# A change to a kernel

A Trainium2 kernel in raw Bass. Each change is traced through the code before it is run; then its result is given, and at the end why.

## The inputs

From the reference program:

~~~python
kernel_name = 'mk_vit_tower_d1_tok_img768_r4_3ce28e'
~~~

The reference program's inputs, by name, type and shape:

~~~text
x: float32 [64, 3, 64, 64]
L0_tok_gamma: float32 [3840]
L0_tok_beta: float32 [3840]
L0_tok_W: float32 [3840, 192]
L0_tok_b: float32 [192]
L0_attn_W_qkv: float32 [192, 576]
L0_attn_b_qkv: float32 [576]
L0_attn_W_proj: float32 [192, 192]
L0_attn_b_proj: float32 [192]
L0_attn_W_gp: float32 [192, 49]
L0_attn_alpha: float32 []
L0_ffn_v_w: float32 [192]
L0_ffn_v_b: float32 []
L0_ffn_gate_w: float32 [192, 8]
L0_ffn_gate_b: float32 [8]
L0_ffn_w1: float32 [8, 192, 768]
L0_ffn_b1: float32 [8, 768]
L0_ffn_w2: float32 [8, 768, 192]
L0_ffn_b2: float32 [8, 192]
L0_ffn_out_w: float32 [2, 192]
L0_ffn_out_b: float32 [192]
L0_ffn_bk_scale: float32 [192]
~~~

## The kernel

This version passes the check below. Parts that the changes do not touch are left out, as marked.

~~~python
from contextlib import ExitStack
import concourse.bass as bass
from concourse import mybir
F32 = mybir.dt.float32
F32R = mybir.dt.float32r
BF16 = mybir.dt.bfloat16
I32 = mybir.dt.int32
U32 = mybir.dt.uint32
ACT = mybir.ActivationFunctionType
ALU = mybir.AluOpType
AX = mybir.AxisListType
P = 128
IMAGES, PLACES, D = 64, 16, 192
TOKENS = IMAGES * PLACES
TILES = TOKENS // P
HALF = TILES // 2
SPLIT = 2
HT = HALF * P
LO = 128
HI = D - LO
SHIFTS = 5
FEATURES = 3840
CHUNKS = 8
INNER = 6
ORDER = (0, 6, 1, 7, 2, 3, 4, 5)
# ... lines 26 to 32 stand in the diff
VG = D + GROUPS
VGE = VG + VG % 2
E, F = 8, 768
FC = F // P
FH = F // 2
TOP = 2
BLOCKS = (TOP * TOKENS - E) // P + E
EVEN = BLOCKS + BLOCKS % 2
BCOLS = EVEN + 2
FAR = 2 * TOP * TOKENS
PAIRS = E // 2
BR = E
# ... lines 45 to 58 left out
C_PART = C_TILE + TOP * TILES
C_OFF = C_PART + 1
C_ALL = C_OFF + P
def tower(nc, pixels, mult_w, edge_w, gammas_betas, tok_b, wqkv, wpg, b_proj, alpha, gate, w1, bias1, w2, b2, spec_w, bk,
          consts, out):
    hn2_rows = nc.dram_tensor("hn2_rows", (TOKENS, D), F32, kind="Internal").ap()
    with ExitStack() as ctx:
# ... lines 66 to 69 left out
        bank = [ctx.enter_context(nc.psum_tensor(f"bank{i}", [P, 512], F32)) for i in range(5, 8)]
        psT = ctx.enter_context(nc.psum_tensor("psT", [P, 4, 512], F32))
        psE = ctx.enter_context(nc.psum_tensor("psE", [P, 512], F32))
        b0, b1, b2k, b3 = (psT[:, i, :] for i in range(4))
        b4 = psE[:, :]
        b5, b6, b7 = (t[:, :] for t in bank)
        cst = sb("cst", [P, C_ALL])
        sizes = [2 * TOKENS, TOKENS, 2 * D, CHUNKS * (D + 1), D, P, 840]
        with ExitStack() as lent:
            X = lent.enter_context(nc.sbuf_tensor("X", [P, CHUNKS, TOKENS], F32))
            early = lent.enter_context(nc.sbuf_tensor("early", [P, sum(sizes)], F32))
            tah, tal, tbb, tbh = (lent.enter_context(nc.sbuf_tensor(n, [P, TOKENS], F32R))
# ... lines 82 to 84 left out
        with ExitStack() as lent:
            gah, gal, gbb, gbl = (lent.enter_context(nc.sbuf_tensor(n, [P, VGE], F32R))
                                  for n in ("gah", "gal", "gbb", "gbl"))
# ... lines 88 to 93 stand in the diff
        sqsum = part[1]
        We = part[2].rearrange("p (a n) -> p a n", a=2)[0:EDGE]
        weff = part[3].rearrange("p (a n) -> p a n", a=CHUNKS)
        bacc = part[4]
        one = part[5]
        gb = sb("gb", [P, (2 * SHIFTS + 1) * CHUNKS])
        gam, bet = (gb[:, i * CHUNKS * SHIFTS:(i + 1) * CHUNKS * SHIFTS].rearrange("p (c s) -> p c s", c=CHUNKS)
                    for i in range(2))
        mult = gb[:, 2 * CHUNKS * SHIFTS:]
        tokb = sb("tokb", [P, D])
        g_sb = sb("g_sb", [P, D])
        bw_sb = sb("bw_sb", [P, D])
# ... lines 106 to 118 left out
        sd = sb("sd", [P, TILES])
        warm = sb("warm", [P, 1])
# ... lines 121 to 129 stand in the diff
        wpb = sb("wpb", [HI, VG])
        wvTa = sb("wvTa", [P, D + 1])
# ... lines 132 to 135 left out
        qk = sb("qk", [P, 4, TOKENS])
        q0, k0, q1, k1 = qk[:, 0], qk[:, 1], qk[0:HI, 2], qk[0:HI, 3]
        hg = qk[:, 0, 0:F]
        hT = qk[:, 1, 0:F].rearrange("p (c n) -> p c n", n=P)
# ... lines 140 to 147 left out
        Wt = attn[:, 0:INNER * SHIFTS * D].rearrange("p (a s n) -> p a s n", a=INNER, s=SHIFTS)
# ... lines 149 to 168 left out
        before = sb("before", [P, E * TILES])
# ... lines 170 to 177 left out
        JH, JB = TOP * TILES * P // 2, TOP * TILES * BCOLS
        ohoff = shared[:, 0:JH].bitcast(BF16).rearrange("p (r n) -> p r n", n=P)
# ... lines 180 to 183 left out
        wtab = shared[:, JH + JB:JH + JB + 3 * JB // 2].bitcast(BF16).rearrange("p (r a n) -> p r a n", a=3, n=BCOLS)
# ... lines 185 to 193 left out
        nblk = sb("nblk", [1, 4], I32)
# ... lines 195 to 213 left out
        ysb = (g_sb, bw_sb, *(hn[:, i, :] for i in range(4)))
        gate_ps = (b2k, b3)
        o_ps = ((b2k, b3), (b6, b5))
        vg = psT[:, 2:4, :].rearrange("p a (b n) -> p a b n", b=2)
        ident = cst[:, C_ID:C_ID + P]
        diag = cst[:, C_DIAG:C_DIAG + P]
        ones = cst[:, C_ONE:C_ONE + P]
# ... lines 221 to 227 stand in the diff
            a_ge pe_hgT v_hgT pe_y v_y d_scatter pe_base v_out v_gidx
            p_pass v_sq p_done d_lo p_b1 v_xl t_col p_clear a_q1 p_q1 a_g1 p_g1 a_t v_t v_cw
            p_cw pe_wtab v_wslot d_base p_tabr v_gid v_gwm a_vps a_g a_hi v_blk a_tabr a_top v_top a_hn
            v_nmr v_hnb v_var a_sd v_off pe_sc p_lo p_grow""".split()
        S = {n: sem(n) for n in names}
        d_x = [sem(f"d_x{c}") for c in range(CHUNKS)]
        d_wa = [sem(f"d_wa{i}") for i in range(PAIRS)]
        d_wb = [sem(f"d_wb{i}") for i in range(PAIRS)]
        d_w = [sem(f"d_w{c}") for c in range(CHUNKS)]
        block = ctx.enter_context(nc.Block())
        @block.sync
        def _(sp):
            sp.dma_start(gb[:, :], gammas_betas).then_inc(S["s_gb"], 16)
            for c in ORDER:
                k = CROWS[c]
                if c < INNER:
                    sp.dma_start(Wt[:, c, :, :], mult_w[c]).then_inc(d_w[c], 16)
                else:
                    sp.dma_start(We[:, c - INNER, :], edge_w[c - INNER]).then_inc(d_w[c], 16)
                sp.dma_start(X[0:k, c, :], pixels[c, 0:k, :]).then_inc(d_x[c], 16)
            sp.dma_start(cst[:, :], consts).then_inc(S["s_cst"], 16)
            sp.dma_start(tokb[:, :], tok_b.partition_broadcast(P)).then_inc(S["s_tokb"], 16)
            sp.dma_start(wqa[:, :], wqkv[0:LO]).then_inc(S["s_qkv"], 16)
            sp.dma_start(wqb[:, :], wqkv[LO:]).then_inc(S["s_qkv"], 16)
            sp.dma_start(wpa[:, :], wpg[0:LO]).then_inc(S["s_wp"], 16)
            sp.dma_start(wpb[:, :], wpg[LO:]).then_inc(S["s_wp"], 16)
            sp.dma_start(bpr[:, :], b_proj.partition_broadcast(P)).then_inc(S["s_bpr"], 16)
            sp.dma_start(sig[:, 0:1], alpha.partition_broadcast(P)).then_inc(S["s_alpha"], 16)
            sp.dma_start(wgate[:, :], gate[0:LO]).then_inc(S["s_gate"], 16)
            sp.dma_start(wgateb[:, :], gate[LO:]).then_inc(S["s_gate"], 16)
            sp.dma_start(last_w[0:E, :], b2).then_inc(S["s_sw"], 16)
# ... lines 259 to 265 stand in the diff
                for i in range(2):
                    sp.dma_start(w1p[i * HI:(i + 1) * HI, pair, BL, :],
                                 w1[pair, LO:D, :].rearrange("e p f -> p e f")).then_inc(d_wb[g], 16)
# ... lines 269 to 274 stand in the diff
            sp.wait_ge(S["pe_o"], 2)
            sp.wait_ge(S["p_hb"], 2)
            for e in range(E):
                sp.dma_start(w2s[:, e * FC:(e + 1) * FC, :],
                             w2[e].rearrange("(p c) d -> p c d", c=FC)).then_inc(S["s_w2"], 16)
            sp.wait_ge(S["p_ones"], 4)
            sp.wait_ge(S["v_feat"], 1)
            for r in range(2):
                sp.dma_start(rows_last[E + r:E + r + 1, :].rearrange("r (b n) -> r b n", n=PLACES),
                             z[:, r, :]).then_inc(S["d_feat"], 16)
            for f in range(2):
                sp.wait_ge(S["v_out"], 2 * f + 2)
                sp.dma_start(out[f * HT:(f + 1) * HT].rearrange("(t p) d -> p t d", p=P),
                             hb[:, half[f], :]).then_inc(S["d_base"], 16)
            sp.wait_ge(S["d_base"], 32)
        @block.gpsimd
        def _(pool):
            pool.memset(hnTb[HI:HI + 1, :], 1.0).then_inc(S["p_ones"], 1)
# ... lines 293 to 301 left out
            def low_parts(src_a, src_b, ah, al, bb, bl, high, done):
                pool.wait_ge(S[high], 4)
                pool.tensor_tensor(al, src_a, ah.bitcast(F32), ALU.subtract).then_inc(S[done], 1)
                pool.wait_ge(S[done], 1)
                pool.tensor_tensor(bl[0:HI], src_b[0:HI], bb[0:HI].bitcast(F32), ALU.subtract).then_inc(S[done], 1)
                pool.wait_ge(S[done], 2)
                pool.tensor_tensor(bl[96:97], src_b[HI:HI + 1], bl[HI:HI + 1].bitcast(F32),
                                   ALU.subtract).then_inc(S[done], 1)
                pool.wait_ge(S[done], 3)
            low_parts(wqa[:, 0:2 * D], wqb[:, 0:2 * D], qah[:, :], qal[:, :], qbb[:, :], qbl[:, :], "a_q1", "p_q1")
            def low_of_pair(g, low, rows):
# ... lines 313 to 323 stand in the diff
            for i, g in enumerate((gah, gal, gbb, gbl)):
                pool.memset(g[:, VG:VGE].bitcast(F32), 0.0).then_inc(S["p_clear"], 1)
# ... lines 326 to 330 left out
            pool.wait_ge(S["v_h"], 2)
            pool.wait_ge(S["v_hnb"], 2)
            for f in range(2):
                pool.tensor_tensor(hb[:, half[f], :], h[:, half[f], :],
                                   bpr[:, :].unsqueeze(1).broadcast_to([P, HALF, D]),
                                   ALU.add).then_inc(S["p_hb"], 1)
            pool.wait_ge(S["p_hb"], 2)
            for e in THIN_POOL:
# ... lines 339 to 344 stand in the diff
            low_of_pair(1, BL, HI)
            low_of_pair(2, BL, HI)
            for i, b in enumerate((b1h, b1l)):
                pool.dma_start(w1p[HI + i:HI + i + 1, :, BL, :], b.bitcast(F32)).then_inc(S["d_bias"], 16)
# ... lines 349 to 351 left out
            done = [0]
            def grown(ins):
                done[0] += 1
                ins.then_inc(S["p_grow"], 1)
                pool.wait_ge(S["p_grow"], done[0])
# ... lines 357 to 370 left out
            pool.tensor_tensor(tabr[:, :, 1, :], ohblk[:, :, :],
                               cst[:, C_TILE:C_TILE + TOP * TILES].unsqueeze(2).broadcast_to([P, TOP * TILES, BCOLS]),
                               ALU.mult).then_inc(S["p_tabr"], 1)
# ... lines 374 to 381 stand in the diff
            def gather(b, parity, index, copied):
                pool.wait_ge(S["pe_xT"], b - 1)
# ... lines 384 to 388 left out
            def scatter(b, index, rows, earlier):
# ... lines 390 to 394 left out
                pool.indirect_dma_start(out, bass.IndirectOffsetOnAxis(index, 0), rows[:, :], None,
                                        bounds_check=last_row, oob_is_err=False, compute_op=ALU.add
                                        ).then_inc(S["d_scatter"], 16)
# ... lines 398 to 403 stand in the diff
            pool.wait_ge(S["p_cw"], 1)
            pool.tensor_tensor(cwr[:, 0, :], weight, cwb[:, 0, :], ALU.subtract).then_inc(S["p_cw"], 1)
            pool.wait_ge(S["p_cw"], 2)
            pool.tensor_copy(cwb[:, 1, :], cwr[:, 0, :]).then_inc(S["p_cw"], 1)
            pool.wait_ge(S["p_cw"], 3)
            pool.tensor_tensor(cwr[:, 1, :], cwr[:, 0, :], cwb[:, 1, :], ALU.subtract).then_inc(S["p_cw"], 1)
            pool.wait_ge(S["p_cw"], 4)
# ... lines 411 to 416 stand in the diff
                                   ALU.mult).then_inc(S["p_cw"], 1)
                pool.wait_ge(S["p_cw"], 6 + i)
# ... lines 419 to 426 left out
            with pool.Fori(0, inner) as i:
# ... lines 428 to 431 left out
            gather(inner * 2 + 10, 0, cur[:, 0:1], inner * 2 + 1)
            for k in range(4):
                scatter(inner * 2 + 6 + k, cur[:, 2 + k % 2:3 + k % 2], ysb[k % 2], inner * 32 + 96 + 16 * k)
            pool.wait_ge(S["d_scatter"], inner * 32 + 160)
# ... lines 436 to 442 stand in the diff
                k = CROWS[c]
                act.activation(Xsq[0:k, i % 2, :], X[0:k, c, :], ACT.Square).then_inc(S["a_sq"], 1)
            def high_parts(src_a, src_b, ah, bb, bl, done):
                act.activation(ah, src_a, ACT.Copy).then_inc(S[done], 1)
                act.activation(bb[0:HI], src_b[0:HI], ACT.Copy).then_inc(S[done], 1)
                act.activation(bb[HI:P], src_b[0:HI], ACT.Copy).then_inc(S[done], 1)
                act.activation(bl[HI:HI + 1], src_b[HI:HI + 1], ACT.Copy).then_inc(S[done], 1)
# ... lines 450 to 459 stand in the diff
            def norm_rows(src, f):
                for t in range(f * HALF + SPLIT, (f + 1) * HALF):
                    act.activation(hn[:, t, :], src[:, t, :], ACT.Identity, bias=nmr[:, t:t + 1],
                                   scale=rstd[:, t:t + 1]).then_inc(S["a_hn"], 1)
# ... lines 464 to 472 left out
            act.activation(wvTa[:, :], b4[:, 0:D + 1], ACT.Copy).then_inc(S["a_wvT"], 1)
            act.activation(wvTb[:, :], b4[0:HI, 256:256 + D + 1], ACT.Copy).then_inc(S["a_wvT"], 1)
            def mixed_weights():
                act.wait_ge(S["pe_wg"], 1)
                act.activation(wga[:, :], b4[:, 0:VG], ACT.Copy).then_inc(S["a_wg"], 1)
                act.activation(wgb[:, :], b4[0:HI + 1, 256:256 + VG], ACT.Copy).then_inc(S["a_wg"], 1)
# ... lines 479 to 481 left out
            def high_rows(f, bank_a):
                act.wait_ge(S["pe_hT"], 2 * f + 1)
                act.activation(tah[:, cols[f]], bank_a, ACT.Copy).then_inc(S["a_t"], 1)
                act.wait_ge(S["pe_hT"], 2 * f + 2)
                act.activation(tbb[0:HI, cols[f]], b6[0:HI, :], ACT.Copy).then_inc(S["a_t"], 1)
                act.wait_ge(S["a_t"], 3 * f + 2)
                act.activation(tbh[0:HI, cols[f]], tbb[0:HI, cols[f]].bitcast(F32), ACT.Copy).then_inc(S["a_t"], 1)
# ... lines 489 to 498 left out
            act.wait_ge(S["v_h"], 2)
# ... lines 500 to 519 left out
            def share_values(f):
                act.wait_ge(S["a_vp"], f + 1)
                act.activation(vps[:, half[f], :], vp[:, half[f], :], ACT.Copy,
                               scale=sig[:, 3:4]).then_inc(S["a_vps"], 1)
# ... lines 524 to 526 left out
            def take_weights(f):
                act.wait_ge(S["pe_AT"], f + 1)
                act.activation(AT[:, half[f], :].rearrange("p t n -> p (t n)"), (b0, b1)[f],
                               ACT.Copy).then_inc(S["a_AT"], 1)
# ... lines 531 to 537 left out
            act.activation(sig[:, 1:2], sig[:, 0:1], ACT.Exp, scale=-1.0).then_inc(S["a_sig"], 1)
# ... lines 539 to 545 left out
            act.wait_ge(S["p_hb"], 2)
# ... lines 547 to 559 left out
            for f in range(2):
# ... lines 561 to 564 left out
                act.wait_ge(S["a_hn"], (f + 3) * (HALF - SPLIT))
                act.dma_start(hn2_rows[f * HT:(f + 1) * HT].rearrange("(t p) d -> p t d", p=P),
# ... lines 567 to 573 stand in the diff
            act.activation(slope[0:IMAGES, :], b4[0:IMAGES, 0:PLACES], ACT.Copy).then_inc(S["a_vT"], 1)
            act.activation(slope[IMAGES:P, ::-1], b4[0:IMAGES, 0:PLACES], ACT.Copy).then_inc(S["a_vT"], 1)
# ... lines 576 to 580 left out
            act.activation(tabr[:, :, 0, :], ohblk[:, :, :], ACT.Copy,
                           scale=cst[:, C_PART:C_PART + 1]).then_inc(S["a_tabr"], 1)
            for i in range(OFF_ACT):
                r = TOP * TILES - OFF_ACT + i
                act.activation(offsq[:, i, :], cst[:, C_OFF:C_OFF + P], ACT.Square, bias=slotf[:, r:r + 1],
                               scale=-1.0).then_inc(S["a_off"], 1)
            for i in range(OFF_ACT):
                r = TOP * TILES - OFF_ACT + i
                act.wait_ge(S["a_off"], OFF_ACT + i)
                act.activation(ohoff[:, r, :], offsq[:, i, :], ACT.Relu, bias=cst[:, C_ONE:C_ONE + 1],
                               scale=-1.0).then_inc(S["a_off"], 1)
            act.wait_ge(S["p_ones"], 4)
            for f in range(2):
                act.wait_ge(S["pe_combT"], f + 1)
                act.activation(rows_last[0:E, cols[f]], (b5, b6)[f][0:E, :], ACT.Copy).then_inc(S["a_combT"], 1)
            act.wait_ge(S["v_emap"], 1)
            n = act.value_load(nblk[0:1, 0:1], min_val=TOP * TOKENS // P, max_val=EVEN)
            def high_x(b):
                act.activation(xan[:, :], b7[:, 0:P], ACT.Copy, scale=-1.0).then_inc(S["a_xh"], 1)
                act.activation(xbb[0:HI, :], b7[0:HI, P:2 * P], ACT.Copy, scale=-1.0).then_inc(S["a_xh"], 1)
                act.wait_ge(S["a_xh"], b * 4 + 2)
                act.activation(xah[:, :], xan[:, :].bitcast(F32), ACT.Copy, scale=-1.0).then_inc(S["a_xh"], 1)
                act.activation(xbh[0:HI, :], xbb[0:HI, :].bitcast(F32), ACT.Copy, scale=-1.0).then_inc(S["a_xh"], 1)
# ... lines 604 to 626 left out
        def _(dve):
            count = [0]
            def link(ins):
                count[0] += 1
                ins.then_inc(S["v_chain"], 1)
                dve.wait_ge(S["v_chain"], count[0])
            dve.memset(one[:, :], 1.0).then_inc(S["v_one"], 1)
            link(dve.memset(sqsum[:, :], 0.0))
# ... lines 635 to 648 stand in the diff
                                         ALU.add).then_inc(S["v_acc"], 1)
            def sum_squares(i):
                k = CROWS[ORDER[i]]
                dve.wait_ge(S["a_sq"], i + 1)
                dve.wait_ge(S["v_sq"], i + 1)
                dve.scalar_tensor_tensor(sqsum[0:k], Xsq[0:k, i % 2, :], mult[0:k, ORDER[i]:ORDER[i] + 1], sqsum[0:k],
                                         ALU.mult, ALU.add).then_inc(S["v_sq"], 1)
            link(dve.memset(bacc[:, :], 0.0))
            made = added = 0
# ... lines 658 to 673 stand in the diff
                    sum_squares(n - 1)
            sum_squares(CHUNKS - 1)
            dve.wait_ge(S["s_cst"], 16)
            dve.tensor_copy(offb[:, :], cst[:, C_OFF:C_OFF + P]).then_inc(S["v_off"], 1)
# ... lines 678 to 683 stand in the diff
            link(dve.tensor_scalar(st[:, 0, :].rearrange("p (a b) -> p a b", b=2), tview[:, :, :, D], -1.0 / FEATURES,
                                   None, ALU.mult))
            link(dve.tensor_tensor(st[:, 1, :], st[:, 0, :], st[:, 0, :], ALU.mult))
            link(dve.scalar_tensor_tensor(st[:, 2, :], b4[:, 0:TILES], 1.0 / FEATURES, st[:, 1, :],
                                          ALU.mult, ALU.subtract))
            dve.tensor_scalar(st[:, 5, :], st[:, 2, :], EPS, None, ALU.add).then_inc(S["v_var"], 1)
# ... lines 690 to 698 stand in the diff
                                                   ALU.mult, ALU.add)
                link(ins)
                for t in range(f * HALF, (f + 1) * HALF):
                    ins = dve.scalar_tensor_tensor(h[:, t, :], tv[t][:, 0:D], st[:, 3, t:t + 1], ttmp[:, t, :],
                                                   ALU.mult, ALU.add)
# ... lines 704 to 710 stand in the diff
                for t in range(f * HALF, (f + 1) * HALF):
                    ins = dve.bn_stats(bn6[:, t, :], src[:, t, :])
                link(ins)
                for t in range(f * HALF, (f + 1) * HALF):
                    ins = dve.bn_aggr(mv[:, t, :], bn6[:, t, :])
                link(ins)
                dve.tensor_scalar(var[:, half[f]], mv[:, half[f], 1], EPS, None, ALU.add).then_inc(S["v_var"], 1)
                if between:
                    between()
# ... lines 720 to 724 left out
                for t in range(f * HALF, f * HALF + SPLIT):
                    ins = dve.tensor_scalar(hn[:, t, :], src[:, t, :], mv[:, t, 0:1], rstd[:, t:t + 1],
                                            ALU.subtract, ALU.mult)
                ins.then_inc(S["v_hnb"], 1)
            def low_rows(f, bank_a):
                dve.wait_ge(S["a_t"], 3 * f + 2)
                dve.tensor_tensor(tal[:, cols[f]], bank_a, tah[:, cols[f]].bitcast(F32), ALU.subtract)
                dve.tensor_tensor(tbb[HI:P, cols[f]], b6[0:HI, :], tbb[0:HI, cols[f]].bitcast(F32),
                                  ALU.subtract).then_inc(S["v_t"], 1)
# ... lines 734 to 738 left out
            def low_heads(f):
                dve.wait_ge(S["pe_qk"], 3 * f + 3)
                dve.tensor_copy(q1[:, cols[f]], b5[0:HI, :])
                dve.tensor_copy(k1[:, cols[f]], b5[HI:P, :]).then_inc(S["v_qk"], 1)
            def groups_less_max(f):
                dve.wait_ge(S["a_gelu"], f + 1)
                g = gw[:, half[f], :]
                link(dve.tensor_reduce(gred[:, 0, half[f]], g, AX.X, ALU.max))
                dve.tensor_tensor(g, g, gred[:, 0, half[f]].unsqueeze(2).broadcast_to([P, HALF, GROUPS]),
                                  ALU.subtract).then_inc(S["v_gsub"], 1)
# ... lines 749 to 805 left out
            for f in range(2):
                dve.wait_ge(S["pe_o"], f + 1)
                dve.wait_ge(S["p_hb"], f + 1)
                for i in range(2):
                    hv = hb[:, f * HALF + 2 * i:f * HALF + 2 * i + 2, :]
                    ins = dve.tensor_tensor(hv, o_ps[f][i].rearrange("p (b n) -> p b n", b=2)[:, :, 0:D], hv, ALU.add)
# ... lines 812 to 819 left out
            for t in range(TILES):
                ins = dve.max(m8[:, t, :], gv[:, t // HALF, t % HALF, 0:E])
# ... lines 822 to 827 left out
            for t in range(TILES):
                ins = dve.max_index(i8[:, t, :], m8[:, t, :], gv[:, t // HALF, t % HALF, 0:E])
            link(ins)
            for j in range(TOP):
                ins = dve.tensor_tensor(oh[:, j], i8[:, :, j].unsqueeze(2).broadcast_to([P, TILES, E]),
# ... lines 833 to 836 left out
            dve.tensor_tensor(lg[:, :, :].rearrange("p (f t) e -> p f t e", f=2), gv[:, :, :, 0:E],
                              by(m8[:, :, 0]).unsqueeze(3).broadcast_to([P, 2, HALF, E]),
                              ALU.subtract).then_inc(S["v_lsub"], 1)
            dve.tensor_tensor(best[:, :, :], m8[:, :, 0:TOP].rearrange("p t j -> p j t"),
                              m8[:, :, 0].unsqueeze(1).broadcast_to([P, TOP, TILES]),
                              ALU.subtract).then_inc(S["v_top"], 1)
# ... lines 843 to 855 left out
            link(dve.tensor_tensor(blk[:, 2, :], blk[:, 1, :], blk[:, 0, :], ALU.subtract))
            link(dve.scalar_tensor_tensor(slot[:, :, :], blk[:, 2, :].unsqueeze(2).broadcast_to([P, E, TILES]),
                                          float(P), rank[:, :, :], ALU.mult, ALU.add))
            for j in range(TOP):
                ins = dve.tensor_tensor(ohp[:, j], oh[:, j], slot[:, :, :].rearrange("p e t -> p t e"), ALU.mult)
            link(ins)
            with nc.allow_low_precision("whole numbers below 4096"):
                link(dve.tensor_reduce(sloti[:, 0, :], ohp[:, :, :, :].rearrange("p j t e -> p (j t) e"), AX.X,
                                       ALU.add))
            dve.tensor_scalar(sloti[:, 2, :], sloti[:, 0, :], -P, None, ALU.bitwise_and)
# ... lines 866 to 871 stand in the diff
            dve.sem_inc(S["v_blk"], 1)
            for r in range(JT - OFF_ACT):
                dve.tensor_scalar(ohoff[:, r, :], offb[:, :], slotf[:, r:r + 1], None,
                                  ALU.is_equal).then_inc(S["v_tabr"], 1)
            link(dve.tensor_tensor(emt[:, :, :],
                                   cst[0:1, C_BLK:C_BLK + BCOLS].unsqueeze(2).broadcast_to([1, BCOLS, E - 1]),
                                   blk[0:1, 1, 0:E - 1].unsqueeze(1).broadcast_to([1, BCOLS, E - 1]), ALU.is_ge))
            link(dve.tensor_scalar(nblk[:, 2:3], blk[0:1, 1, E - 1:E], 1.0, None, ALU.add))
            dve.tensor_reduce(emtf[:, :], emt[:, :, :], AX.X, ALU.add)
            link(dve.tensor_scalar(nblk[:, 0:1], nblk[:, 2:3], -2, None, ALU.bitwise_and))
# ... lines 882 to 889 left out
            dve.tensor_scalar(gid[:, :], gidr[:, :], TOKENS - 1, None, ALU.bitwise_and).then_inc(S["v_gid"], 1)
# ... lines 891 to 903 left out
            for j in range(TOP):
                ins = dve.tensor_tensor(combt[:, j], oh[:, j], cw[:, j, :].unsqueeze(2).broadcast_to([P, TILES, E]),
                                        ALU.mult)
            link(ins)
            dve.tensor_tensor(comb[:, :, :], combt[:, 0], combt[:, 1], ALU.add).then_inc(S["v_comb"], 1)
            dve.wait_ge(S["p_grow"], 3 + 2 * ON_POOL)
            def grow_chain(start, stop):
                for n in range(start, stop):
                    w = n + 1
# ... lines 913 to 919 stand in the diff
                link(dve.tensor_tensor(det[:, 0:2], top[:, PLACES:PLACES + 2], top[:, PLACES:PLACES + 2], ALU.mult))
                link(dve.tensor_tensor(det[:, 2:3], det[:, 0:1], det[:, 1:2], ALU.add))
                dve.tensor_tensor(prod[:, 0], ahead[:, PLACES:PLACES + 2, :],
                                  back[:, 0, :].unsqueeze(1).broadcast_to([IMAGES, 2, PLACES]), ALU.mult)
# ... lines 924 to 930 stand in the diff
                dve.scalar_tensor_tensor(z[:, 0, :], prod[:, 2, 1], det[:, 6:7], prod[:, 0, 0], ALU.mult, ALU.add)
                link(dve.scalar_tensor_tensor(z[:, 1, :], prod[:, 2, 0], det[:, 4:5], prod[:, 0, 1], ALU.mult, ALU.add))
                dve.tensor_scalar(z[:, :, :], z[:, :, :], -10.0, 10.0, ALU.max, ALU.min).then_inc(S["v_feat"], 1)
            def low_x(b):
                dve.wait_ge(S["a_xh"], b * 4 + 2)
                dve.scalar_tensor_tensor(xal[:, :], b7[:, 0:P], -1.0, xan[:, :].bitcast(F32), ALU.mult, ALU.subtract)
                dve.scalar_tensor_tensor(xbb[HI:P, :], b7[0:HI, P:2 * P], -1.0, xbb[0:HI, :].bitcast(F32), ALU.mult,
                                         ALU.subtract).then_inc(S["v_xl"], 1)
# ... lines 939 to 947 left out
            def take_y(b, parity, earlier):
# ... lines 949 to 951 left out
                dve.tensor_scalar(ysb[parity][:, :], b4[:, 0:D], wslot[:, 1, bass.ds(b, 1)], None,
# ... lines 953 to 955 left out
            def add_base(q):
                dve.wait_ge(S["pe_base"], q + 1)
                dve.tensor_tensor(hb[:, 2 * q:2 * q + 2, :],
                                  (b5, b6)[q % 2].rearrange("p (b n) -> p b n", b=2)[:, :, 0:D],
# ... lines 960 to 966 stand in the diff
            dve.sem_inc(S["v_wslot"], 1)
            link(dve.tensor_tensor(wslot[:, 0, :], wparts[:, 1, :], wparts[:, 2, :], ALU.add))
            link(dve.tensor_tensor(wslot[:, 1, :], wparts[:, 0, :], wslot[:, 0, :], ALU.add))
            for b in range(6):
                take_h(b)
                low_x(b + 2)
# ... lines 973 to 991 left out
        def _(pe):
# ... lines 993 to 995 left out
            def idle_work(bank, times):
                for _ in range(times):
                    pe.matmul(bank.rearrange("p (a n) -> p a n", n=P), offb[:, :],
                              offb[:, :].unsqueeze(1).broadcast_to([P, 4, P]), start=True, stop=True)
            pe.wait_ge(S["v_one"], 1)
            for i in range(WARM):
                pe.matmul(b7[:, 0:P], one, one, start=True, stop=True)
# ... lines 1003 to 1010 stand in the diff
                for j in range(ON_DVE, SHIFTS if c < INNER else 0):
                    pe.matmul(b6[:, 0:D], bet[0:k, c, j:j + 1].broadcast_to([k, P]), Wt[:, c, j, :],
                              start=(i == 0 and j == ON_DVE), stop=False, skip_group_check=True)
                pe.wait_ge(d_x[c], 16)
                for t in range(TILES):
# ... lines 1016 to 1022 stand in the diff
            mm.then_inc(S["t_sum"], 1)
# ... lines 1024 to 1027 left out
            idle_work(b7, 3)
            pe.wait_ge(S["v_var"], 1)
            pe.transpose(b4[:, 0:LO], wqa[:, V:V + LO], ident)
            pe.transpose(b4[:, LO:D + 1], wqb[:, V:V + LO], ident[0:HI + 1, 0:HI + 1])
            pe.transpose(b4[0:HI, 256:256 + LO], wqa[:, V + LO:V + D], ident)
# ... lines 1033 to 1039 left out
            pe.matmul(b4[0:HI + 1, 256:256 + VG], wvTa[:, LO:D + 1], wpa[:, :], start=True, stop=False,
                      skip_group_check=True)
            pe.matmul(b4[0:HI + 1, 256:256 + VG], wvTb[:, LO:D + 1], wpb[:, :], start=False, stop=True,
                      skip_group_check=True).then_inc(S["pe_wg"], 1)
            pe.wait_ge(S["p_ones"], 2)
            def turn_rows(f, n, low, turned):
                pe.wait_ge(S["v_hnb"], n)
                pe.wait_ge(S["a_hn"], n * (HALF - SPLIT))
                for t in range(HALF):
                    mm = pe.transpose((b7, b4)[f][:, tok(t)], hn[:, f * HALF + t, 0:LO], ident)
                mm.then_inc(S[turned], 1)
# ... lines 1051 to 1057 stand in the diff
            for f in range(2):
                for i, dst in enumerate((b0, b1, b5)):
                    part = slice(i * LO, (i + 1) * LO)
                    if f > 0:
                        if i < 2:
                            pe.wait_ge(S["a_q"], i + 1)
                        else:
                            pe.wait_ge(S["v_qk"], f)
# ... lines 1066 to 1073 left out
                    pe.matmul(dst, qbb[:, part], tbb[:, cols[f]], start=False, stop=True).then_inc(S["pe_qk"], 1)
# ... lines 1075 to 1077 left out
                pe.wait_ge(S["v_h"], 2)
                if f > 0:
                    pe.wait_ge(S["a_vp"], f)
                pe.wait_ge(S["p_g1"], 3)
                for t in range(HALF):
                    dst = vg[:, t // 2, t % 2, 0:VGE]
                    T = f * HALF + t
# ... lines 1085 to 1088 left out
                    mm = pe.matmul(dst, tbh[0:97, tok(T)], gbl[0:97, :], start=False, stop=True)
                mm.then_inc(S["pe_vg"], 1)
            def turn_groups(f):
                pe.wait_ge(S["v_gw"], f + 1)
                pe.wait_ge(S["a_q"], f + 3)
                for t in range(HALF):
                    mm = pe.transpose((b0, b1)[f][0:GROUPS, tok(t)], gw[:, f * HALF + t, :], ident)
                mm.then_inc(S["pe_gwT"], 1)
            def scores(f, tiles):
                pe.wait_ge(S["a_q"], 2 * f + 2)
                pe.wait_ge(S["v_qk"], f + 1)
                for t in tiles:
                    T = f * HALF + t
                    dst = (b7, b4)[f][:, tok(t)]
                    pe.matmul(dst, q0[:, tok(T)], k0[:, tok(T)], start=True, stop=False)
                    mm = pe.matmul(dst, q1[:, tok(T)], k1[:, tok(T)], start=False, stop=True)
                return mm
            def group_products(f):
                pe.wait_ge(S["a_gwT"], f + 1)
                for t in range(HALF):
                    T = f * HALF + t
                    mm = pe.matmul((b6, b5)[f][:, tok(t)], gwT[:, tok(T)], gwT[:, tok(T)], start=True, stop=True)
# ... lines 1111 to 1113 left out
            def turn_weights(f):
                pe.wait_ge(S["v_A"], f + 1)
                for t in range(HALF):
                    mm = pe.transpose((b0, b1)[f][:, tok(t)], Aw[:, f * HALF + t, :], ident)
                mm.then_inc(S["pe_AT"], 1)
            def shared_values(f):
# ... lines 1120 to 1122 left out
                for T in range(f * HALF, (f + 1) * HALF):
                    pe.matmul(attended(T), gwm[:, T, :], vps[:, T, :], start=(T % 2 == 0), stop=False,
                              skip_group_check=True)
            def scored_values(f):
                pe.wait_ge(S["a_AT"], f + 1)
                for T in range(f * HALF, (f + 1) * HALF):
                    mm = pe.matmul(attended(T), AT[:, T, :], vp[:, T, :], start=False, stop=True,
                                   skip_group_check=True)
                mm.then_inc(S["pe_o"], 1)
# ... lines 1132 to 1144 left out
            def gate_logits(tiles):
                for T in tiles:
                    t, dst = T % HALF, gate_ps[T // HALF]
                    pe.matmul(dst[:, t * 16:t * 16 + E + 1], hnTa[:, tok(T)], wgate[:, :], start=True, stop=False)
                    mm = pe.matmul(dst[:, t * 16:t * 16 + E + 1], hnTb[:, tok(T)], wgateb[:, :], start=False,
# ... lines 1150 to 1153 left out
            idle_work(b1, 5)
            pe.wait_ge(S["a_hT"], 1)
            pe.wait_ge(S["v_hT"], 1)
            gate_logits(range(3))
            turn_rows(1, 4, b1, "pe_h2T")
            gate_logits(range(3, HALF)).then_inc(S["pe_gate"], 1)
            pe.wait_ge(S["a_hT"], 2)
            pe.wait_ge(S["v_hT"], 2)
            gate_logits(range(HALF, TILES)).then_inc(S["pe_gate"], 1)
# ... lines 1163 to 1169 stand in the diff
            pe.matmul(b5[:, 256:256 + E * TILES], cst[:, C_TRI:C_TRI + P], mo, start=True,
                      stop=True).then_inc(S["pe_rank"], 1)
            idle_work(b1, 10)
            pe.wait_ge(S["a_tabr"], 1)
            pe.wait_ge(S["p_tabr"], 1)
            JT = TOP * TILES
            for r in range(JT):
                if r < JT - OFF_ACT:
                    pe.wait_ge(S["v_tabr"], r + 1)
                else:
                    pe.wait_ge(S["a_off"], r - JT + 2 * OFF_ACT + 1)
                mm = pe.matmul(b2k[:, 0:2 * BCOLS], ohoff[:, r, :], tabr[:, r, :, :].rearrange("p a b -> p (a b)"),
                               start=(r == 0), stop=(r == JT - 1))
            mm.then_inc(S["pe_tab"], 1)
            idle_work(b1, 8)
            pe.wait_ge(S["v_comb"], 1)
            for f in range(2):
                for t in range(HALF):
                    mm = pe.transpose((b5, b6)[f][0:E, tok(t)], comb[:, f * HALF + t, :], ident)
                mm.then_inc(S["pe_combT"], 1)
# ... lines 1190 to 1192 left out
            pe.wait_ge(S["d_bias"], 32)
# ... lines 1194 to 1200 left out
            def turn_x(rows):
                pe.transpose(b7[:, 0:P], rows[:, 0:LO], ident)
                pe.transpose(b7[0:HI, P:2 * P], rows[:, LO:D], ident).then_inc(S["pe_xT"], 1)
            def up(part, e, b):
                dst = (b0, b1)[part][:, 0:FH]
# ... lines 1206 to 1211 left out
                if part == 0:
                    pe.wait_ge(S["v_xl"], b + 1)
                pe.matmul(dst, xal[:, :], piece(AH), start=False, stop=False)
                pe.matmul(dst, xbb[:, :], piece(BH), start=False, stop=True).then_inc(S[f"pe_up{part}"], 1)
            def turn_h():
                for c in range(FC):
                    part = c // 3
                    mm = pe.transpose((b2k, b3)[part][:, (c % 3) * P:(c % 3 + 1) * P], hg[:, c * P:(c + 1) * P],
                                      ident)
                    if c % 3 == 2:
                        mm.then_inc(S["pe_hgT"], 1)
            def down(e):
                for c in range(FC):
                    mm = pe.matmul(b4[:, 0:D], hT[:, c, :], w2s[:, bass.ds(e * FC + c, 1), :], start=(c == 0),
                                   stop=(c == FC - 1))
                mm.then_inc(S["pe_y"], 1)
# ... lines 1228 to 1230 left out
            pe.wait_ge(S["a_xh"], 4)
            up(0, first, 0)
# ... lines 1233 to 1243 stand in the diff
                                   start=True, stop=True)
                mm.then_inc(S["pe_base"], 1)
            e_down = pe.snap(last_expert, min_val=0, max_val=E - 1)
# ... lines 1247 to 1250 left out
            pe.wait_ge(S["a_ge"], 2)
            turn_h()
# ... lines 1253 to 1258 stand in the diff
            for q in range(TILES // 2):
                if q >= 2:
# ... lines 1261 to 1266 left out
            half_n = pe.value_load(nblk[0:1, 2:3], min_val=TOP * TOKENS // P // 2, max_val=EVEN // 2)
# ... lines 1268 to 1315 left out
def lay_pixels(x):
# ... lines 1317 to 1321 left out
    inner = padded[:, :, 1:65, 1:65]
# ... lines 1323 to 1382 left out
~~~

## The check

Each version is built for the chip and then run in the instruction-level simulator with its race detector on. The run must end, and the outputs must be finite and agree with the reference within bounds. A version can fail by a data race, a semaphore race, a deadlock, NaN or inf, wrong values, a read of memory that it has not written, or a refusal by the build. The simulator fills memory that was never written with NaN and refuses most reads of bytes that still belong to an earlier tile. The race detector takes semaphore waits and drains, with what follows from them, as order. Queue order serves between TensorE's matmuls and transposes, except in the row-tile case below; on another engine it does not order a compute instruction's write after an earlier compute instruction's read, whatever the distance. It also counts as data races, when nothing orders them, two engines on one PSUM bank and 32-partition quadrant, reads included; two matmuls from different row tiles of one tiling mode into one bank and quadrant; and two Pool instructions in which different Q7 cores both read or both write the same 16 partitions, the cores being counted from each operand's start partition. A wait on an engine's compute instruction covers its earlier compute instructions. Most reads of SBUF or PSUM bytes last written under another tensor's name are refused, padding included.

## Change 1, to the kernel above

~~~diff
--- before.py
+++ after.py
@@ -26,7 +26,7 @@
 ON_DVE = 4
 WARM = 18
 ON_POOL, AT_FIRST = 9, 6
-OFF_ACT = 4
+OFF_ACT = 3
 EDGE = 96
 CROWS = [P] * INNER + [EDGE] * 2
 GROUPS = 49
@@ -88,6 +88,9 @@
         shared = sb("shared", [P, TOP * TILES * (P // 2 + BCOLS + 3 * BCOLS // 2)])
         w1p = sb("w1p", [P, E, 4, F])
         w1r = w1p.bitcast(F32R)
+        b1r = shared[0:BR, TOKENS:TOKENS + F]
+        b1h = shared[0:BR, 0:F].bitcast(F32R)
+        b1l = shared[32:32 + BR, 0:F].bitcast(F32R)
         starts = [sum(sizes[:i]) for i in range(len(sizes) + 1)]
         part = [early[:, starts[i]:starts[i + 1]] for i in range(len(sizes))]
         Xsq = part[0].rearrange("p (a n) -> p a n", a=2)
@@ -121,9 +124,6 @@
         nmr = sb("nmr", [P, TILES])
         hnTa = sb("hnTa", [P, TOKENS])
         hnTb = sb("hnTb", [HI + 1, TOKENS])
-        b1r = hnTa[0:BR, 0:F]
-        b1h = hnTb[0:BR, 0:F].bitcast(F32R)
-        b1l = hnTa[32:32 + BR, 0:F].bitcast(F32R)
         wqa = spot[5]
         wqb = sb("wqb", [HI + 1, 3 * D])
         wpa = sb("wpa", [P, VG])
@@ -221,7 +221,7 @@
         half = [slice(0, HALF), slice(HALF, TILES)]
         cols = [slice(0, HT), slice(HT, TOKENS)]
         names = """s_cst s_gb s_tokb s_qkv s_wp s_bpr s_alpha s_gate s_sw d_b1 d_bias s_w2 s_bk v_weff a_sq
-            v_chain v_one v_acc t_sum v_h p_hb pe_hT a_hT pe_qk a_q v_qk pe_vg a_vp a_gelu v_gsub
+            v_chain v_one v_acc t_sum t_beta a_w v_h p_hb pe_hT a_hT pe_qk a_q v_qk pe_vg a_vp a_gelu v_gsub
             a_gexp v_gw pe_gwT a_gwT pe_wvT a_wvT pe_wg a_wg pe_gw v_csub a_cexp v_A pe_AT a_AT pe_o d_hn2
             pe_h2T v_hT pe_gate v_v pe_vT a_vT a_off v_clip v_lsub a_lexp v_M pe_rank v_tabr pe_tab v_tab v_emap
             p_ones a_sig v_sig v_comb pe_combT v_feat d_feat v_sw a_combT d_xg0 d_xg1 pe_xT a_xh pe_up0 pe_up1
@@ -259,7 +259,6 @@
             sp.dma_start(last_w[E:E + 3, :], spec_w).then_inc(S["s_sw"], 16)
             sp.wait_ge(S["p_ones"], 3)
             sp.dma_start(scales[E:E + 3, :], bk.partition_broadcast(3)).then_inc(S["s_bk"], 16)
-            sp.dma_start(b1r, bias1).then_inc(S["d_b1"], 16)
             def first_weights(g):
                 pair = slice(2 * g, 2 * g + 2)
                 sp.dma_start(w1p[:, pair, AL, :], w1[pair, 0:LO, :].rearrange("e p f -> p e f")).then_inc(d_wa[g], 16)
@@ -269,6 +268,7 @@
             first_weights(3)
             sp.wait_ge(S["t_sum"], 1)
             first_weights(0)
+            sp.dma_start(b1r, bias1).then_inc(S["d_b1"], 16)
             first_weights(1)
             sp.wait_ge(S["pe_vg"], 2)
             first_weights(2)
@@ -313,11 +313,6 @@
                 pool.wait_ge(S["a_hi"], HIGHS.index((2 * g + 1, low)) + 1)
                 pool.dma_start(w1p[0:rows, 2 * g:2 * g + 2, low, :], w1p[0:rows, 2 * g:2 * g + 2, low - 1, :],
                                accum_op=ALU.add).then_inc(S["d_lo"], 16)
-            pool.wait_ge(S["d_b1"], 16)
-            pool.tensor_copy(b1h, b1r).then_inc(S["p_b1"], 1)
-            pool.wait_ge(S["p_b1"], 1)
-            pool.tensor_tensor(b1l, b1r, b1h.bitcast(F32), ALU.subtract).then_inc(S["p_b1"], 1)
-            pool.wait_ge(S["p_b1"], 2)
             pool.wait_ge(S["t_sum"], 1)
             pool.memset(gbl[HI:P, :].bitcast(F32), 0.0).then_inc(S["p_clear"], 1)
             pool.wait_ge(S["p_clear"], 3)
@@ -339,6 +334,12 @@
                 pool.wait_ge(S["a_hi"], HIGHS.index((e, BL)) + 1)
                 pool.tensor_tensor(w1p[0:HI, e, BL, :], w1p[0:HI, e, BL, :], w1p[0:HI, e, BH, :],
                                    ALU.add).then_inc(S["p_lo"], 1)
+            pool.wait_ge(S["d_b1"], 16)
+            pool.wait_ge(S["pe_vg"], 2)
+            pool.tensor_copy(b1h, b1r).then_inc(S["p_b1"], 1)
+            pool.wait_ge(S["p_b1"], 1)
+            pool.tensor_tensor(b1l, b1r, b1h.bitcast(F32), ALU.subtract).then_inc(S["p_b1"], 1)
+            pool.wait_ge(S["p_b1"], 2)
             pool.wait_ge(d_wb[2], 32)
             pool.wait_ge(S["p_lo"], len(THIN_POOL))
             low_of_pair(1, AL, P)
@@ -374,8 +375,6 @@
             grow_chain(AT_FIRST, ON_POOL)
             pool.wait_ge(S["v_emap"], 1)
             pool.wait_ge(S["d_hn2"], 32)
-            inner = pool.value_load(nblk[0:1, 1:2], min_val=TOP * TOKENS // P // 2 - 5, max_val=EVEN // 2 - 5)
-            last_row = pool.to_reg(TOKENS - 1)
             def gather_rows(rows, index, landed):
                 pool.indirect_dma_start(rows[:, :], None, hn2_rows,
                                         bass.IndirectOffsetOnAxis(index, 0)).then_inc(landed, 16)
@@ -398,6 +397,8 @@
             pool.wait_ge(S["v_gid"], 1)
             for b in range(2):
                 gather_rows(xg[b], gid[:, b:b + 1], S[f"d_xg{b}"])
+            inner = pool.value_load(nblk[0:1, 1:2], min_val=TOP * TOKENS // P // 2 - 5, max_val=EVEN // 2 - 5)
+            last_row = pool.to_reg(TOKENS - 1)
             pool.wait_ge(S["v_cw"], 1)
             weight = cw[:, :, :].rearrange("p j t -> p (j t)")
             pool.tensor_copy(cwb[:, 0, :], weight).then_inc(S["p_cw"], 1)
@@ -411,6 +412,7 @@
             pool.tensor_copy(cwb[:, 2, :], cwr[:, 1, :]).then_inc(S["p_cw"], 1)
             pool.wait_ge(S["p_cw"], 5)
             pool.wait_ge(S["pe_tab"], 1)
+            pool.wait_ge(S["v_xl"], 1)
             for i in range(3):
                 pool.tensor_tensor(wtab[:, :, i, :], ohblk[:, :, :],
                                    cwb[:, i, :].unsqueeze(2).broadcast_to([P, TOP * TILES, BCOLS]),
@@ -436,7 +438,19 @@
             pool.sem_inc(S["p_done"], 1)
         @block.scalar
         def _(act):
+            def first_product(c):
+                act.wait_ge(S["s_gb"], 16)
+                act.wait_ge(d_w[c], 16)
+                if c < INNER:
+                    ins = act.activation(weff[:, c, 0:D], Wt[:, c, 0, :], ACT.Copy, scale=gam[:, c, 0:1])
+                else:
+                    ins = act.activation(weff[0:EDGE, c, 0:D], We[:, c - INNER, :], ACT.Copy,
+                                         scale=gam[0:EDGE, c, 0:1])
+                ins.then_inc(S["a_w"], 1)
+            first_product(ORDER[0])
             for i, c in enumerate(ORDER):
+                if i + 1 < CHUNKS:
+                    first_product(ORDER[i + 1])
                 act.wait_ge(d_x[c], 16)
                 if i >= 2:
                     act.wait_ge(S["v_sq"], i)
@@ -450,10 +464,10 @@
             act.wait_ge(S["s_qkv"], 32)
             act.wait_ge(S["p_clear"], 2)
             high_parts(wqa[:, 0:2 * D], wqb[:, 0:2 * D], qah[:, :], qbb[:, :], qbl[:, :], "a_q1")
+            act.wait_ge(S["t_col"], 1)
+            act.activation(g_sb[:, :], b5[:, 0:D], ACT.Copy).then_inc(S["a_g"], 1)
             act.wait_ge(S["v_var"], 1)
             act.activation(st[:, 6, :], st[:, 5, :], ACT.Sqrt).then_inc(S["a_sd"], 1)
-            act.wait_ge(S["t_col"], 1)
-            act.activation(g_sb[:, :], b5[:, 0:D], ACT.Copy).then_inc(S["a_g"], 1)
             def deviation(f, turn):
                 act.wait_ge(S["v_var"], turn)
                 act.activation(sd[:, half[f]], var[:, half[f]], ACT.Sqrt).then_inc(S["a_sd"], 1)
@@ -567,7 +581,6 @@
                               hn[:, half[f], :]).then_inc(S["d_hn2"], 16)
                 if f == 0:
                     high_w1(15, 16)
-                    act.wait_ge(S["d_bias"], 32)
                 act.wait_ge(S["pe_h2T"], 2 * f + 1)
                 act.activation(hnTa[:, cols[f]], (b7, b4)[f], ACT.Copy).then_inc(S["a_hT"], 1)
             act.wait_ge(S["pe_vT"], 1)
@@ -635,14 +648,14 @@
             dve.sem_inc(S["v_sq"], 1)
             dve.wait_ge(S["s_gb"], 16)
             dve.tensor_copy(weff[:, :, D:D + 1], mult.unsqueeze(2))
-            def effective(c, i, done):
+            def effective(n, c, i, done):
                 dst = weff[:, c, 0:D]
-                if i == 0:
-                    ins = dve.tensor_scalar(dst, Wt[:, c, 0, :], gam[:, c, 0:1], None, ALU.mult)
+                if i == 1:
+                    dve.wait_ge(S["a_w"], n + 1)
                 else:
                     dve.wait_ge(S["v_weff"], done)
-                    ins = dve.scalar_tensor_tensor(dst, Wt[:, c, i, :], gam[:, c, i:i + 1], dst, ALU.mult, ALU.add)
-                ins.then_inc(S["v_weff"], 1)
+                dve.scalar_tensor_tensor(dst, Wt[:, c, i, :], gam[:, c, i:i + 1], dst, ALU.mult, ALU.add
+                                         ).then_inc(S["v_weff"], 1)
             def shifted(rows, k, c, i, done):
                 dve.wait_ge(S["v_acc"], done)
                 dve.scalar_tensor_tensor(bacc[0:k], rows, bet[0:k, c, i:i + 1], bacc[0:k], ALU.mult,
@@ -658,16 +671,16 @@
             for n, c in enumerate(ORDER):
                 dve.wait_ge(d_w[c], 16)
                 if c < INNER:
-                    for i in range(SHIFTS):
-                        effective(c, i, made)
+                    for i in range(1, SHIFTS):
+                        effective(n, c, i, made)
                         made += 1
-                        if i < ON_DVE:
-                            shifted(Wt[:, c, i, :], P, c, i, added)
+                        if n > 0:
+                            shifted(Wt[:, c, i - 1, :], P, c, i - 1, added)
                             added += 1
+                    for i in range(ON_DVE if n == 0 else 0):
+                        shifted(Wt[:, c, i, :], P, c, i, added)
+                        added += 1
                 else:
-                    dve.tensor_scalar(weff[0:EDGE, c, 0:D], We[:, c - INNER, :], gam[0:EDGE, c, 0:1], None,
-                                      ALU.mult).then_inc(S["v_weff"], 1)
-                    made += 1
                     shifted(We[:, c - INNER, :], EDGE, c, 0, added)
                     added += 1
                 if n > 0:
@@ -678,6 +691,9 @@
             dve.wait_ge(S["s_sw"], 32)
             dve.wait_ge(S["s_bk"], 16)
             dve.tensor_tensor(last_w[:, :], last_w[:, :], scales[:, :], ALU.mult).then_inc(S["v_sw"], 1)
+            dve.wait_ge(S["t_beta"], 1)
+            dve.wait_ge(S["s_tokb"], 16)
+            link(dve.tensor_tensor(bw_sb[:, :], b6[:, 0:D], tokb[:, :], ALU.add))
             dve.wait_ge(S["t_sum"], 1)
             tview = psT[:, :, :].rearrange("p a (b n) -> p a b n", b=2)
             tv = [tview[:, t // 2, t % 2, :] for t in range(TILES)]
@@ -690,9 +706,7 @@
             dve.wait_ge(S["a_sd"], 1)
             link(dve.reciprocal(st[:, 3, :], st[:, 6, :]))
             link(dve.tensor_tensor(st[:, 4, :], st[:, 0, :], st[:, 3, :], ALU.mult))
-            dve.wait_ge(S["s_tokb"], 16)
             dve.wait_ge(S["a_g"], 1)
-            link(dve.tensor_tensor(bw_sb[:, :], b6[:, 0:D], tokb[:, :], ALU.add))
             def make_h(f):
                 for t in range(f * HALF, (f + 1) * HALF):
                     ins = dve.scalar_tensor_tensor(ttmp[:, t, :], g_sb[:, :], st[:, 4, t:t + 1], bw_sb[:, :],
@@ -704,7 +718,6 @@
                 ins.then_inc(S["v_h"], 1)
                 dve.wait_ge(S["v_h"], f + 1)
             def take_low_rows(f, bank):
-                dve.wait_ge(S["d_bias"], 32)
                 dve.wait_ge(S["pe_h2T"], 2 * f + 2)
                 dve.tensor_copy(hnTb[0:HI, cols[f]], bank[0:HI, :]).then_inc(S["v_hT"], 1)
             def norm(src, f, turn, between=None):
@@ -866,6 +879,7 @@
             link(dve.tensor_scalar(sloti[:, 1, :], sloti[:, 0, :], P - 1, None, ALU.bitwise_and))
             dve.tensor_copy(slotf[:, :], sloti[:, 1, :])
             JT = TOP * TILES
+            dve.wait_ge(S["d_bias"], 32)
             link(dve.tensor_tensor(ohblk[:, :, :], sloti[:, 2, :].unsqueeze(2).broadcast_to([P, JT, BCOLS]),
                                    cst[:, C_BLK128:C_BLK128 + BCOLS].unsqueeze(1).broadcast_to([P, JT, BCOLS]),
                                    ALU.is_equal))
@@ -913,7 +927,7 @@
                     link(dve.tensor_tensor(step[:, w:], grow[:, n, w:], grow[:, n + 1, w:], ALU.add))
                     link(dve.scalar_tensor_tensor(grow[:, n + 2, w:], grow[:, n + 1, w - 1:WIDE - 1],
                                                   slope[:, n:n + 1], step[:, w:], ALU.mult, ALU.add))
-            def features(between):
+            def features():
                 top = grow[0:IMAGES, PLACES + 1, :]
                 ahead = grow[0:IMAGES, 1:PLACES + 1, :].rearrange("p n w -> p w n")
                 dve.tensor_copy(back[:, :, :], grow[IMAGES:P, PLACES:0:-1, PLACES:PLACES + 2].rearrange("p n w -> p w n"))
@@ -924,7 +938,6 @@
                 dve.tensor_tensor(prod[:, 1], ahead[:, PLACES - 1:PLACES + 1, :],
                                   back[:, 1, :].unsqueeze(1).broadcast_to([IMAGES, 2, PLACES]), ALU.mult)
                 link(dve.reciprocal(det[:, 3:4], det[:, 2:3]))
-                between()
                 dve.tensor_tensor(prod[:, 2], prod[:, 0], prod[:, 1], ALU.add)
                 link(dve.tensor_scalar(det[:, 4:7], top[:, PLACES:PLACES + 3], det[:, 3:4], None, ALU.mult))
                 link(dve.tensor_scalar(prod[:, 0], prod[:, 2], det[:, 5:6], None, ALU.mult))
@@ -960,7 +973,8 @@
                                   hb[:, 2 * q:2 * q + 2, :], ALU.add).then_inc(S["v_out"], 1)
             grow_chain(ON_POOL, PLACES)
             low_x(0)
-            features(lambda: low_x(1))
+            features()
+            low_x(1)
             middle = dve.value_load(nblk[0:1, 3:4], min_val=TOP * TOKENS // P // 2 - 4, max_val=EVEN // 2 - 4)
             dve.wait_ge(S["pe_wtab"], 1)
             link(dve.tensor_copy(wparts[:, :, :].rearrange("p a b -> p (a b)"), b4[:, 0:3 * BCOLS]))
@@ -1003,8 +1017,11 @@
             made = 0
             for i, c in enumerate(ORDER):
                 k = CROWS[c]
-                made += SHIFTS if c < INNER else 1
-                pe.wait_ge(S["v_weff"], made)
+                if c < INNER:
+                    made += SHIFTS - 1
+                    pe.wait_ge(S["v_weff"], made)
+                else:
+                    pe.wait_ge(S["a_w"], i + 1)
                 mm = pe.matmul(b5[:, 0:D], one[0:k], weff[0:k, c, 0:D], start=(i == 0), stop=(i == CHUNKS - 1))
                 if i == CHUNKS - 1:
                     mm.then_inc(S["t_col"], 1)
@@ -1016,7 +1033,8 @@
                     pe.matmul(tview[:, t // 2, t % 2, 0:D + 1], X[0:k, c, tok(t)], weff[0:k, c, :],
                               start=(i == 0 and t % 2 == 0), stop=(i == CHUNKS - 1), skip_group_check=True)
             pe.wait_ge(S["v_acc"], 2 + INNER * ON_DVE)
-            pe.matmul(b6[:, 0:D], one, bacc[:, :], start=False, stop=True, skip_group_check=True)
+            pe.matmul(b6[:, 0:D], one, bacc[:, :], start=False, stop=True,
+                      skip_group_check=True).then_inc(S["t_beta"], 1)
             pe.wait_ge(S["v_sq"], CHUNKS + 1)
             for t in range(TILES):
                 mm = pe.matmul(b4[:, t:t + 1], sqsum[:, tok(t)], one[:, 0:1], start=True, stop=True)
@@ -1051,7 +1069,7 @@
                 for t in range(HALF):
                     mm = pe.transpose(low[0:HI, tok(t)], hn[:, f * HALF + t, LO:D], ident)
                 mm.then_inc(S[turned], 1)
-            idle_work(b7, 8)
+            idle_work(b7, 2)
             turn_rows(0, 1, b6, "pe_hT")
             pe.wait_ge(S["a_g"], 1)
             idle_work(b5, 2)
@@ -1163,7 +1181,7 @@
             pe.wait_ge(S["v_v"], 1)
             pe.matmul(b4[0:IMAGES, 0:PLACES], vx[:, :, :].rearrange("p t i -> p (t i)"), places[:, :], start=True,
                       stop=True).then_inc(S["pe_vT"], 1)
-            idle_work(b1, 7)
+            idle_work(b1, 4)
             pe.wait_ge(S["v_M"], 1)
             mo = M[:, :, :].rearrange("p t e -> p e t")
             pe.matmul(b5[:, 0:E * TILES], ones, mo, start=True, stop=True)
@@ -1233,11 +1251,6 @@
             up(1, first, 0)
             pe.wait_ge(S["d_xg1"], 16)
             turn_x(xg[1])
-            pe.wait_ge(S["p_cw"], 8)
-            for r in range(JT):
-                mm = pe.matmul(b4[:, 0:3 * BCOLS], ohoff[:, r, :], wtab[:, r, :, :].rearrange("p a b -> p (a b)"),
-                               start=(r == 0), stop=(r == JT - 1))
-            mm.then_inc(S["pe_wtab"], 1)
             def base(q):
                 for i in range(2):
                     mm = pe.matmul((b5, b6)[q % 2][:, i * 256:i * 256 + D], rows_last[:, tok(2 * q + i)], last_w[:, :],
@@ -1253,6 +1266,11 @@
             up(1, e_up, 1)
             pe.wait_ge(S["d_xg0"], 32)
             turn_x(xg[0])
+            pe.wait_ge(S["p_cw"], 8)
+            for r in range(JT):
+                mm = pe.matmul(b4[:, 0:3 * BCOLS], ohoff[:, r, :], wtab[:, r, :, :].rearrange("p a b -> p (a b)"),
+                               start=(r == 0), stop=(r == JT - 1))
+            mm.then_inc(S["pe_wtab"], 1)
             pe.wait_ge(S["a_combT"], 2)
             pe.wait_ge(S["v_sw"], 1)
             pe.wait_ge(S["d_feat"], 32)
~~~

### Trace

1. Hunks in order.
 - `OFF_ACT` 4 to 3.
 - `b1r/b1h/b1l` become views of `shared`, leaving `hnTa/hnTb`.
 - New semaphores `t_beta`, `a_w`.
 - The SP `bias1` load follows `first_weights(0)`.
 - The Pool bias split moves behind the THIN_POOL adds.
 - Pool register loads move behind two gathers; Pool waits `v_xl` 1 before `wtab`.
 - ACT forms the first product into `weff`; `g_sb` copy moves ahead of the Sqrt.
 - `d_bias` waits leave ACT and `take_low_rows`; one is added before `ohblk`.
 - DVE `effective` starts at i=1; `bw_sb` is made earlier from b6; `low_x(1)` follows `features`.
 - PE waits for `weff` change; the bacc matmul increments `t_beta`; idle counts shrink; the `wtab` matmuls into b4 move behind the third `turn_x`.

2. OFF_ACT=3. JT=16, so DVE writes `ohoff` for r=0..12 (`v_tabr` 1..13) and ACT for 13..15. ACT issues 3 squares (`a_off` 1..3), and each Relu waits `OFF_ACT + i` = 3, 4, 5, but square i is already covered by 3. PE for r=13 waits 13-16+6+1=4, for r=15 waits 6. The counts meet the producers exactly.

3. Geometry of `shared`. BLOCKS=2040//128+8=23, EVEN=24, BCOLS=26. `shared` has 16*(64+13*2+39)=2064 words; JH=1024, JB=416. `ohoff` is words 0..1023; `wtab` is 1440..2063. `b1r` is words 1024..1791 on partitions 0..7; `b1h` and `b1l` are words 0..767 on partitions 0..7 and 32..39. All are inside the tensor and disjoint from each other.

4. Does `b1r` land on live bytes? The second lent block holds four tensors of VGE=242 words, 968 in all, and `shared` is allocated after it closes. If both start where X starts, gah..gbl are words 0..967, below 1024. `b1r` lies over X chunk 1. SP has passed `t_sum` 1, which follows every X matmul, and PE waits `v_sq` 9 before it, which carries `a_sq` 8 and so ACT's last X read. Nothing of X is live.

5. Do `b1h`/`b1l` overwrite gah while PE reads it? Pool now has `pool.wait_ge(S["pe_vg"], 2)` in front of `tensor_copy(b1h, b1r)`; both value groups are done. `pe_vg` depends on `p_g1` and `v_h`, earlier in Pool's own order, so there is no cycle. `d_b1` is issued by SP before its own `pe_vg` wait. The bytes are last written under the name `shared` before any read.

6. Pool cores. `b1l` starts at partition 32 while its inputs start at 0, so core 0 writes partitions that core 2 wrote in the `w1p` adds. `wait p_b1 1` stands before that subtract and covers earlier Pool compute instructions; `wait p_b1 2` follows it. Closed on both sides.

7. Who overwrites `b1h` before the bias DMA has read it? The first DVE write into `shared` visible is after `wait d_bias 32`, ahead of `ohblk`; `ohoff` writes follow. ACT's `tabr` write needs `ohblk`, and its squares need `slotf`; DVE's `v_blk` increment follows `ohblk`, though ACT's wait is in lines left out. ACT's `ohoff` rows 13..15 are words 832..1023, outside 0..767 anyway. Pool's `tabr` write is behind its own DMA in issue only, which alone is no completion; its input `ohblk` comes after DVE's `d_bias` wait. `b1r` was consumed by Pool behind `p_b1` 2.

8. Removed `d_bias` waits guarded `hnTa`/`hnTb`, where the bias parts lived. Those tensors no longer carry them. PE still waits `d_bias` 32 before the expert products. DVE's new wait needs Pool's pair work, which needs ACT's `high_w1`; nothing printed makes that work wait for `ohblk`. No cycle.

9. `weff`. ORDER=(0,6,1,7,2,3,4,5). ACT writes n=0, `a_w`=1; DVE n=0 i=1 waits `a_w` 1, and i=2,3,4 wait `v_weff` 1,2,3. PE waits 4. At n=1 (c=6) PE waits `a_w` 2; column D of `weff` comes from DVE's earlier copy, covered by PE's `v_weff` 4 wait at n=0. At n=2 `made`=8; at n=7 it is 24. Does ACT block the DVE? Product n is issued at the top of trip n-1, before that trip's `v_sq` wait; the previous trip i=n-2 waits `v_sq` n-2, met by `sum_squares(n-4)` in DVE trip n-3. No cycle. ACT reads Wt after `d_w[c]` and `gam` after `s_gb`; a [P,1] scale is legal for ACTIVATE.

10. `bacc`. n=0 gives 4 shifts, five later inner trips give 4 each (i-1=0..3), edges give 2: 26 = `2 + INNER*ON_DVE`. Each waits `v_acc` = added. PE bets keep j=4 only. The total is unchanged.

11. Early `bw_sb`. DVE waits `t_beta` 1 and then reads b6. PE's next printed b6 write is `turn_rows(0,1,b6)` after `v_hnb` 1, later on DVE. Meanwhile PE writes b4 and b7. ACT's b5 read waits `t_col`; PE's printed return to b5 is behind `a_g`. The Trainium skill's PSUM page makes same-bank overlap between engines an error; none occurs here.

12. `features` without `between`: prod 0 and 1 precede the linked reciprocal, whose wait covers both before prod 2 is formed. `low_x(1)` then supplies `v_xl` 2; PE's `up(0, ·, 1)` can wait for it, as `features` needs only grow values and slope.

13. Pool's `v_xl` 1: needs `low_x(0)`, hence `a_xh` 2, `pe_xT` 1 and `d_xg0` 16, issued by Pool earlier. `v_cw` is set before. `inner` and `last_row` are defined before the loop and scatter calls. No ring.

14. b4 and the moved `wtab`. PE waits `d_xg0` 32 first: the third gather needs `pe_xT` 1 and Pool's order; its index count is in lines left out. DVE stops at `pe_wtab` after `low_x(1)`; PE before it needs `v_xl` 2, `a_ge` 2 and `turn_h` into b2k/b3, none needing `take_h`. No printed `down` precedes the matmuls, so b4 is not overwritten; the later b4 guard (`v_wslot`) is in left-out lines and keeps its relative order.

15. Weighing. No printed line shows a fault. The riskiest new access is `b1h` over the gah bytes, closed by Pool's `pe_vg` 2, with later reuse closed by DVE's `d_bias` 32. Remaining doubt sits in omitted waits around the third gather and `v_blk`. The forecast is a pass.

Verdict before the run: it passes the check (chance of passing: 82 in 100).

### Result

The version passed the check. It also gave the right result on a Trainium2 chip.

## Why change 1 passed

A near version failed with a data race:

~~~text
RaceCondition: Single-core race (core 0)
WRITE(shared) without proper synchronization with prior op WRITE(gbl) which is Pool instruction #18, but this WRITE is only synchronized with Pool instructions through #7. The current op is SDMA packets on HWDGE queue of SP (qSPDynamicHW) engines 0,1,2,3,4,5,6,7 (#36 on engine 0).
Prior Instruction I-145 :  PL Memset wait:S[p_clear]>=6 out=[dt.float32@gbl_set+241:[[242, 128], [1, 1]]] mode=Const constant=0  update:S[p_clear]++1
[cut]
~~~

From that version to this one:

~~~diff
--- before.py
+++ after.py
@@ -89,5 +89,5 @@
         w1p = sb("w1p", [P, E, 4, F])
         w1r = w1p.bitcast(F32R)
-        b1r = shared[0:BR, 4 * VGE:4 * VGE + F]
+        b1r = shared[0:BR, TOKENS:TOKENS + F]
         b1h = shared[0:BR, 0:F].bitcast(F32R)
         b1l = shared[32:32 + BR, 0:F].bitcast(F32R)
~~~

The riskiest spot is the SP load `sp.dma_start(b1r, bias1)`. It is issued after `t_sum` 1 but ahead of SP's `pe_vg` 2 wait, so SP has no order with Pool's later memsets of `gah` to `gbl`, whose memory `shared` takes over.

Only the place of `b1r` keeps it clear. `b1r = shared[0:BR, TOKENS:TOKENS + F]` begins at word 1024.

The near version began at `4 * VGE` = 968. The message names the pair: the SDMA write of `shared` against Pool #18, the memset of `gbl` column 241, with SP synchronized only through Pool #7. Packed without gaps, `gbl` would end at word 967 and could not meet word 968. The four tensors therefore reach further into `shared`. Likely each is padded: at 248 words apiece the end is 992, and column 241 of `gbl` is word 985. Word 1024 is past that. The padding is inferred, but the simulator pass shows that 1024 is clear.

`b1h` and `b1l`, words 0 to 767, do lie over the old tensors. `pool.wait_ge(S["pe_vg"], 2)` orders them after the value matmuls, and `dve.wait_ge(S["d_bias"], 32)` holds the `ohblk` write and what follows it until both bias rows are copied out. The rule, that a write over reused bytes needs order with the earlier write, comes from the message and the check.

The trace in hindsight. The forecast was right. Steps 4, 5 and 7 carry it, but step 4 clears `b1r` with a wrong extent. "gah..gbl are words 0..967" is false: the near run has `gbl` column 241 at word 968 or later of `shared`, likely 985. Step 4 checks only X's readers and never asks whether SP is ordered with Pool's memset.

Step 6 holds: the check counts the Q7 hazard by partitions, so the `w1p` adds, where core 2 writes partitions 32 to 47, count against the core 0 write of `b1l`, and `pool.wait_ge(S["p_b1"], 1)` separates them.

Step 15 names only "the gah bytes"; words 0 to 767 also reach `gal`, `gbb` and, at 248 words apiece, the start of `gbl`.

Steps 7, 8 and 14 left doubts on omitted lines (`v_blk`, `high_w1`, the third gather); the pass settles them for the simulator.

To carry over. When a view is moved into memory released by other tensors, and its writer does not wait for their last writers, check its start against their real end, padding included, and not against the sum of their shapes.
